# A change to a kernel

A Trainium2 kernel in Tile for eight cores. Each change is traced through the code before it is run; then its result is given, and at the end why.

## The inputs

From the reference program:

~~~python
kernel_name = 'mk_conv_preact_d2_conv_nchw384_ee4bc8'
~~~

The reference program's inputs, by name, type and shape, before any split over the cores:

~~~text
x: bfloat16 [16, 384, 32, 32]
L0_conv_qkv_w: bfloat16 [1152, 384]
L0_conv_proj_w: bfloat16 [384, 384]
L0_conv_proj_b: bfloat16 [384]
L1_conv_Wf: bfloat16 [384, 384]
L1_conv_bf: bfloat16 [384]
L1_conv_Wv: bfloat16 [384, 384]
L1_conv_bv: bfloat16 [384]
L1_conv_Wp: bfloat16 [384, 384]
L1_conv_bp: bfloat16 [384]
L1_conv_sim_alpha: bfloat16 [1]
L1_conv_sim_beta: bfloat16 [1]
~~~

## The kernel

This version passes the check below. Parts that the changes do not touch are left out, as marked.

~~~python
import concourse.bass as bass
import concourse.tile as tile
from concourse import mybir
from concourse.libnrt import (
    PhysicalAddress,
    get_dma_mask_from_physical,
    logical_to_physical_core_id,
)
BF = mybir.dt.bfloat16
F32 = mybir.dt.float32
AF = mybir.ActivationFunctionType
AL = mybir.AluOpType
AX = mybir.AxisListType
ET = mybir.EngineType
CORES = 8
P = 128
C = 384
KT = 3
N = 1024
HN = 512
HD0 = 32
SCALE = HD0 ** -0.5
EPS_GN = 1e-5
EPS2 = 1e-24
ALL = [list(range(CORES))]
def input_shard_spec():
    return {"x": (("core_a", "core_b"), None, None, None)}
def _phys(arm, rank):
    return logical_to_physical_core_id(
        arm.logical - arm.logical % CORES + rank, arm.node_id_4, trn_type="TRN2"
    )
def _bc(ap, axis, n):
    a = ap.unsqueeze(axis)
    shape = list(a.shape)
    shape[axis] = n
    return a.to_broadcast(shape)
class K:
    pass
def kernel(tc, ins, outs):
    nc = tc.nc
    out = outs[0]
    from contextlib import ExitStack
    with ExitStack() as keep, ExitStack() as es:
        _body(tc, nc, ins, out, keep, es)
class Step:
    def __init__(self, fn, pe=0, dve=0, need=0, gap=0, due=None, cols=None):
        self.cols = int(pe * 1.9) if cols is None else cols
        self.fn, self.pe, self.dve, self.need, self.gap, self.due = fn, pe, dve, need, gap, due
class Banks:
    def __init__(self, pool):
        self.pool, self.ids, self.pos = pool, [7], 0
    def use(self, ids):
        self.ids, self.pos = list(ids), 0
    def swap(self, old):
        b = self.ids[self.pos % len(self.ids)]
        rest = [self.ids[(self.pos + 1 + i) % len(self.ids)] for i in range(len(self.ids) - 1)]
        self.use(rest + ([] if old is None else [old]))
        return b
    def _next(self, dtype):
        b = self.ids[self.pos % len(self.ids)]
        self.pos += 1
        w = HN if dtype == F32 else 2 * HN
        return self.pool.tile([P, w], dtype, name=f"b{b}_{w}", offset=b * 2048)
    def full(self, dtype=F32):
        return self._next(dtype)
    def small(self, dtype=F32):
        return self._next(dtype)
class SafeBanks(Banks):
    def __init__(self, pool):
        self.pool = pool
    def _next(self, dtype):
        w = HN if dtype == F32 else 2 * HN
        return self.pool.tile([P, w], dtype, name=f"safe_{w}")
def _body(tc, nc, ins, out, keep, es):
# ... lines 75 to 82 left out
    bk = Banks(psum)
# ... lines 84 to 86 left out
    V, A, G, T = nc.vector, nc.scalar, nc.gpsimd, nc.tensor
    g = G
    rounds = []
    for idx, kind in enumerate(("whole", "half", "half")):
        r = K()
        r.idx, r.half, r.safe = idx, kind == "half", False
        r.nch = 1 if r.half else 2
        rounds.append(r)
    last = rounds[-1]
    def load_x(r):
        r.x = x3.tile([P, KT, N], BF, name="x")
# ... lines 98 to 114 left out
    wq3 = [d2.tile([P, KT, HN], BF, name="xn1"), d2.tile([P, KT, HN], BF, name="xn1"),
           d2.tile([P, KT, HN], BF, name="f2")]
# ... lines 117 to 121 left out
    for nm, tag in zip(names, ("f", "f", "y", "y")):
        wn[nm] = d2.tile([P, KT, HN], BF, name=tag)
        nc.sync.dma_start(wn[nm][:, :, 0:C], ins[nm].rearrange("(t p) c -> p t c", p=P))
    def vec(nm, eng):
        b = cp.tile([P, KT], BF, name="b_" + nm)
        with nc.allow_non_contiguous_dma(reason="bias vectors"):
            nc.sync.dma_start(b[:], ins[nm].rearrange("(k p) -> p k", p=P))
        f = cp.tile([P, KT], F32, name="f_" + nm)
        eng.tensor_copy(f[:], b[:])
        return f
    ident = cp.tile([P, P], BF, name="ident")
    V.memset(ident[:], 1.0)
    g.affine_select(
        out=ident[:], in_=ident[:], compare_op=AL.is_equal, fill=0.0, base=0,
        pattern=[[-1, P]], channel_multiplier=1,
    )
    def band(t, pattern, base, mult, width, value):
        V.memset(t, value)
        g.affine_select(
            out=t, in_=t, compare_op=AL.is_ge, fill=0.0, base=base,
            pattern=pattern, channel_multiplier=mult,
        )
        g.affine_select(
            out=t, in_=t, compare_op=AL.is_ge, fill=0.0, base=width - 1 - base,
            pattern=[[-s, n] for s, n in pattern], channel_multiplier=-mult,
        )
    neghalf = cp.tile([P, 32], F32, name="neghalf")
    V.memset(neghalf[:], -0.5)
    ind = cp.tile([P, KT, 32], F32, name="ind")
    band(ind[:], [[P, KT], [-12, 32]], 0, 1, 12, 1.0 / 12.0)
    indT = cp.tile([32, C], F32, name="indT")
    band(indT[:], [[1, C]], 0, -12, 12, 1.0)
    wqkvT = cp.tile([P, KT, 9 * P], BF, name="wqkvT")
    wT = {nm: cp.tile([P, KT, C], BF, name="T_" + nm) for nm in wn}
    pjT, wfT, wvT, wpT = (wT[n] for n in names)
    def tr_w(jobs, act=False):
        ps = bk.full(BF)
        for b, (src, _) in enumerate(jobs):
            for k in range(KT):
                T.transpose(
                    ps[:, b * HN + k * P : b * HN + (k + 1) * P], src[:, k * P : (k + 1) * P], ident[:]
                )
        for b, (_, dst) in enumerate(jobs):
            (A.copy if act else V.tensor_copy)(
                dst, ps[:, b * HN : b * HN + C].rearrange("p (k c) -> p k c", k=KT)
            )
    def tr_qkv(ts, act):
        tr_w([(wq3[t // 3][:, t % 3, 0:C], wqkvT[:, :, t * P : (t + 1) * P]) for t in ts], act)
    def group_aggr(st, nchunk):
        mv = sp.tile([P, KT, 2], F32, name="mv")
        for k in range(KT):
            V.bn_aggr(mv[:, k, :], st[:, k, 0:nchunk, :].rearrange("p n s -> p (n s)"))
        sq = sp.tile([P, KT], F32, name="sq")
        V.tensor_tensor(sq[:], mv[:, :, 0], mv[:, :, 0], op=AL.mult)
        V.tensor_tensor(mv[:, :, 1], mv[:, :, 1], sq[:], op=AL.add)
        return mv
    def group_stats(mv):
        ps = bk.small()
        for k in range(KT):
            T.matmul(
                ps[0:32, 0:2], lhsT=ind[:, k, :], rhs=mv[:, k, :], start=k == 0, stop=k == KT - 1
            )
        gs = sp.tile([32, 2], F32, name="gs")
        V.tensor_copy(gs[:], ps[0:32, 0:2])
        return gs
    def group_rstd(gs, on_pool=True):
        sq = sp.tile([32, 1], F32, name="gsq")
        V.tensor_tensor(sq[:], gs[:, 0:1], gs[:, 0:1], op=AL.mult)
        gr = sp.tile([32, 2], F32, name="gr")
        V.tensor_copy(gr[:, 0:1], gs[:, 0:1])
        va = sp.tile([32, 1], F32, name="va")
        V.scalar_tensor_tensor(va[:], gs[:, 1:2], EPS_GN, sq[:], op0=AL.add, op1=AL.subtract)
        if on_pool:
            g.tensor_tensor(gr[:, 1:2], va[:], neghalf[0:32, 0:1], op=AL.pow)
            return gr
        I32 = mybir.dt.int32
        y = sp.tile([32, 1], F32, name="gy")
        a = sp.tile([32, 1], F32, name="ga")
# ... lines 200 to 210 left out
    def group_coeffs(gr):
        ps = bk.small()
        for k in range(KT):
            T.matmul(
                ps[:, 2 * k : 2 * k + 2], lhsT=indT[:, k * P : (k + 1) * P], rhs=gr[:],
                start=True, stop=True,
            )
        co = sp.tile([P, KT, 2], F32, name="co")
        V.tensor_copy(co[:], ps[:, 0 : 2 * KT].rearrange("p (k s) -> p k s", k=KT))
        return co
    def bn1(r, k, h):
        if k + h == 0:
            r.st = sp.tile([P, KT, 2, 6], F32, name="st")
        if True:
            V.bn_stats(r.st[:, k, h, :], r.x[:, k, h * HN : (h + 1) * HN])
    def gn1m(r):
        r.mv = group_aggr(r.st, 2)
    def gn1a(r):
        r.gs = group_stats(r.mv)
    def gn1b(r):
        r.gr = group_rstd(r.gs)
    def gn1c(r):
        r.co = group_coeffs(r.gr)
    def xn1(r, k, eng):
        if k == 0:
            r.xn = d2.tile([P, KT, N], BF, name="xn")
        eng.tensor_scalar(
            r.xn[:, k, :], r.x[:, k, :], r.co[:, k, 0:1], r.co[:, k, 1:2],
            op0=AL.subtract, op1=AL.mult,
        )
    def alloc_qkv(r):
        h = "h" if r.half else ""
        pl = d2 if r.half else l1
        r.q = pl.tile([P, KT, r.nch * HN], BF, name="q" + h)
        r.k = x3.tile([P, KT, N], BF, name="k")
        r.v = x3.tile([P, 8, 12, 33], BF, name="v")
        g.memset(r.v[:, :, :, 32:33], 1.0)
        r.on = [None] * r.nch
        r.o = [None] * r.nch
    def qk_proj(r, dst, wt, t, ch, act=False):
        ps = bk.full()
        for k in range(KT):
            T.matmul(
                ps[:], lhsT=wqkvT[:, k, wt * P : (wt + 1) * P],
                rhs=r.xn[:, k, ch * HN : (ch + 1) * HN], start=k == 0, stop=k == KT - 1,
            )
        (A.copy if act else V.tensor_copy)(dst()[:, t, ch * HN : (ch + 1) * HN], ps[:])
    def v_proj(r, mt):
        ps = bk.full()
        for k in range(KT):
            T.matmul(
                ps[:, 0:C], lhsT=r.xn[:, k, mt * P : (mt + 1) * P],
                rhs=wqkvT[:, k, 6 * P : 9 * P], start=k == 0, stop=k == KT - 1,
            )
        V.tensor_copy(r.v[:, mt, :, 0:32], ps[:, 0:C].rearrange("p (h d) -> p h d", h=12))
    FULL = lambda fn, gap=0, due=None: Step(fn, 790, 690, 1, gap, due)
    def qstep(r, t, c):
        return FULL(lambda: qk_proj(r, lambda: r.q, t, t, c), 0, r.first + 24 * t + 96 * c)
    def kstep(r, t, c):
        return FULL(
            lambda: qk_proj(r, lambda: r.k, 3 + t, t, c), 0, r.first + 24 * t + 12 * c
        )
    def vstep(r, m):
        return Step(lambda: v_proj(r, m), 600, 560, 1, 0, r.first + 3 * m + (12 if r.idx == 0 else 4))
# ... lines 275 to 278 left out
            Step(lambda: gn1m(r), 0, 600, 0, 0), Step(lambda: gn1a(r), 80, 150, 1, 2),
            Step(lambda: gn1b(r), 0, 250, 0, 0), Step(lambda: gn1c(r), 80, 100, 1, 3),
        ]
        c += [Step(lambda k=k: xn1(r, k, V), 0, 450, 0, 0) for k in range(KT)]
        c += [Step(lambda: alloc_qkv(r))]
        q0 = qstep(r, 0, 0)
        q0.gap = 2
        c += [q0, kstep(r, 0, 0), kstep(r, 0, 1)]
        c += [vstep(r, m) for m in range(8)]
        for t in (1, 2):
            c += [qstep(r, t, 0), kstep(r, t, 0), kstep(r, t, 1)]
        return c
    rcall = cp.tile([P, 16, 12], F32, name="rcall")
    ogrp = K()
    ogrp.n, ogrp.id = 0, None
    def pv(r, ch, gi, m, i, pt, pi):
        if m == 0 and i == 0:
            b = bk.swap(ogrp.id)
            ogrp.id = b
            ogrp.bank = psum.tile([P, HN], F32, name=f"o_ps{b}", offset=b * 2048)
            ogrp.t = ogrp.bank[:, 0:396].rearrange("p (n h d) -> p n h d", n=4, h=3)
        for nt in range(4):
            T.matmul(
                ogrp.t[:, nt, i, :], lhsT=pt[:, pi, nt * P : (nt + 1) * P],
                rhs=r.v[:, m, 3 * gi + i, :], start=m == 0 and i == 0 and nt == 0,
                stop=m == 7, skip_group_check=True,
            )
        if m == 7 and i == 2:
            if gi == 0:
                r.on[ch] = x3.tile([P, 4, C], BF, name="on")
            rc = rcall[:, ogrp.n, :].rearrange("p (n h) -> p n h", n=4)
            ogrp.n += 1
            V.reciprocal(rc, ogrp.t[:, :, :, 32])
            V.tensor_tensor(
                r.on[ch][:, :, gi * 96 : (gi + 1) * 96].rearrange("p n (h d) -> p n h d", h=3),
                ogrp.t[:, :, :, 0:32], _bc(rc, 3, 32), op=AL.mult,
            )
    def warm(n):
        for _ in range(n):
            T.matmul(
                ogrp.bank[:, 396:512], lhsT=ident[:], rhs=wqkvT[:, 0, 0:116], start=False,
                stop=True, skip_group_check=True,
            )
    def o_tr(r, ch, cts, act=False):
        if 0 in cts:
            r.o[ch] = d2.tile([P, KT, HN], BF, name="o")
        ps = bk.full(BF)
        for b, ct in enumerate(cts):
            for nt in range(4):
                T.transpose(
                    ps[:, b * HN + nt * P : b * HN + (nt + 1) * P],
                    r.on[ch][:, nt, ct * P : (ct + 1) * P], ident[:],
                )
        n = len(cts)
        (A.copy if act else V.tensor_copy)(
            r.o[ch][:, cts[0] : cts[0] + n, :].rearrange("p c n -> p (c n)"), ps[:, 0 : n * HN]
        )
    def proj_res(r, ch, ot):
        if ot == 0:
            if ch == 0:
                r.x1 = [None] * r.nch
                r.st2 = sp.tile([P, KT, 2, 6], F32, name="st")
            r.x1[ch] = (d2 if ch == 0 else l1).tile([P, KT, HN], BF, name=f"x1_{ch}")
        ps = bk.full()
        for k in range(KT):
            T.matmul(
                ps[:], lhsT=pjT[:, k, ot * P : (ot + 1) * P],
                rhs=r.o[ch][:, k, :], start=k == 0, stop=k == KT - 1,
            )
        V.scalar_tensor_tensor(
            r.x1[ch][:, ot, :], ps[:], pb[:, ot : ot + 1], r.x[:, ot, ch * HN : (ch + 1) * HN],
            op0=AL.add, op1=AL.add,
        )
    def bn2(r, ch, ot):
        V.bn_stats(r.st2[:, ot, ch, :], r.x1[ch][:, ot, :])
    def gn2m(r):
        r.mv2 = group_aggr(r.st2, r.nch)
    def gn2a(r):
        r.gs2 = group_stats(r.mv2)
        if r.half:
            gs = r.gs2
            r.peer = sp.tile([32, 2], F32, name="peer")
            with tc.collective(
                replica_groups=ALL, shared_outs=[r.peer[:]], sems=1, alternate_barrier_sems=True
            ) as cc:
                (recv,) = cc.sems
                for arm in tc.SwitchCoreId([ET.Pool]):
                    rank = arm.logical % CORES
                    tgt = _phys(arm, rank ^ 1)
                    pa = PhysicalAddress.from_phys(tgt)
                    mask = get_dma_mask_from_physical(arm.pa.phys, tgt)
                    low = mask & -mask
                    cc.remote_dma(
                        r.peer[:], gs[:], remote_sem=recv, pid=pa.pnc, routing_id=pa.rid,
                        dma_engine_mask=low,
                    )
                cc.wait_inc(recv, 1, acquire=[r.peer[:]])
    def gn2b(r):
        gs = r.gs2
        if r.half:
            av = sp.tile([32, 2], F32, name="av")
            V.tensor_tensor(av[:], gs[:], r.peer[:], op=AL.add)
            gs = sp.tile([32, 2], F32, name="gs")
            V.tensor_scalar(gs[:], av[:], 0.5, None, op0=AL.mult)
        r.gr2 = group_rstd(gs, on_pool=r is last)
    def gn2c(r):
        r.co2 = group_coeffs(r.gr2)
    def l1_chain(r, ch, fast=False):
        s = K()
        S = []
        x1 = lambda: r.x1[ch]
        def norm2(k):
            if k == 0:
                s.xn = d2.tile([P, KT, HN], BF, name="xn1")
            V.tensor_scalar(
                s.xn[:, k, :].rearrange("p (f w h) -> p w f h", f=2, w=16),
                x1()[:, k, :].rearrange("p (w f h) -> p w f h", f=2, w=16),
                r.co2[:, k, 0:1], r.co2[:, k, 1:2], op0=AL.subtract, op1=AL.mult,
            )
        def pooled(k):
            if k == 0:
                s.xs = d2.tile([P, KT, 32], F32, name="xs")
                s.xp = d2.tile([P, KT, 32], BF, name="xp")
            v = x1()[:, k, :].rearrange("p (a w f h b) -> p f a h w b", a=4, w=4, f=2, b=4)
            for f in range(2):
                V.tensor_reduce(
                    s.xs[:, k, f * 16 : (f + 1) * 16].rearrange("p (a h) -> p a h", a=4),
                    v[:, f], axis=AX.XY, op=AL.add,
                )
        def pooled2():
            V.tensor_scalar(s.xs[:], s.xs[:], 1.0 / 16.0, None, op0=AL.mult)
            for k in range(KT):
                V.tensor_scalar(
                    s.xs[:, k, :], s.xs[:, k, :], r.co2[:, k, 0:1], r.co2[:, k, 1:2],
                    op0=AL.subtract, op1=AL.mult,
                )
            V.tensor_copy(s.xp[:], s.xs[:])
        def pooled_mm():
            ps = bk.small()
            for gi in range(4):
                for ct in range(KT):
                    T.matmul(
                        ps[:, ct * 32 + gi * 8 : ct * 32 + gi * 8 + 8],
                        lhsT=s.xT[:, gi, ct * P : (ct + 1) * P], rhs=pm[:], start=True, stop=True,
                    )
            s.xs = d2.tile([P, KT, 32], F32, name="xs")
            s.xp = d2.tile([P, KT, 32], BF, name="xp")
            v = ps[:, 0:96].rearrange("p (k m) -> p k m", k=KT)
            V.tensor_copy(s.xp[:], v)
            V.tensor_copy(s.xs[:], v)
        def fproj(dt):
            if dt == 0:
                s.f = d2.tile([P, KT, HN], BF, name="f")
                s.f2 = d2.tile([P, KT, HN], BF, name="f2")
            ps = bk.full()
            for k in range(KT):
                T.matmul(
                    ps[:], lhsT=wfT[:, k, dt * P : (dt + 1) * P], rhs=s.xn[:, k, :],
                    start=k == 0, stop=k == KT - 1,
                )
            if fast:
                A.activation(s.f[:, dt, :], ps[:], AF.Identity, bias=bf_[:, dt : dt + 1])
                V.tensor_tensor(s.f2[:, dt, :], s.f[:, dt, :], s.f[:, dt, :], op=AL.mult)
            else:
                V.tensor_scalar(s.f[:, dt, :], ps[:], bf_[:, dt : dt + 1], None, op0=AL.add)
                g.tensor_tensor(s.f2[:, dt, :], s.f[:, dt, :], s.f[:, dt, :], op=AL.mult)
        def xtr(g2):
            if g2 == 0:
                s.xT = d2.tile([P, 4, C], BF, name="xT")
            ps = bk.full(BF)
            for b in range(2):
                gi = 2 * g2 + b
                for k in range(KT):
                    T.transpose(
                        ps[:, b * HN + k * P : b * HN + (k + 1) * P],
                        s.xn[:, k, gi * P : (gi + 1) * P], ident[:],
                    )
            (A.copy if fast else V.tensor_copy)(
                s.xT[:, 2 * g2 : 2 * g2 + 2, :],
                ps[:].rearrange("p (b n) -> p b n", b=2)[:, :, 0:C],
            )
        def centers():
            ps = bk.small()
            for dt in range(KT):
                for k in range(KT):
                    T.matmul(
                        ps[:, dt * 32 : dt * 32 + 32], lhsT=wfT[:, k, dt * P : (dt + 1) * P],
                        rhs=s.xp[:, k, :], start=k == 0, stop=k == KT - 1,
                    )
            s.cen = d2.tile([P, KT, 32], F32, name="cen")
            V.tensor_tensor(
                s.cen[:], ps[:, 0:96].rearrange("p (k m) -> p k m", k=KT), _bc(bf_[:], 2, 32),
                op=AL.add,
            )
            s.c2 = d2.tile([P, KT, 32], F32, name="c2")
            V.tensor_tensor(s.c2[:], s.cen[:], s.cen[:], op=AL.mult)
        def norms():
            ps = bk.small()
            for k in range(KT):
                T.matmul(
                    ps[0:8, 32:64], lhsT=hm32[:, k, :], rhs=s.c2[:, k, :], start=k == 0, stop=k == KT - 1
                )
            for gi in range(4):
                for k in range(KT):
                    T.matmul(
                        ps[:, gi * 8 : gi * 8 + 8], lhsT=s.f2[:, k, gi * P : (gi + 1) * P],
                        rhs=hmb[:, k, :], start=k == 0, stop=k == KT - 1,
                    )
            s.nq = sp.tile([P, 64], F32, name="nq")
            V.memset(s.nq[:, 32:64], 1.0)
            V.tensor_scalar(s.nq[0:8, 32:64], ps[0:8, 32:64], EPS2, None, op0=AL.max)
            V.tensor_scalar(s.nq[:, 0:32], ps[:, 0:32], EPS2, None, op0=AL.max)
        def newton(it):
            I32 = mybir.dt.int32
            if it == 0:
                s.ny = sp.tile([P, 64], F32, name="ny")
                s.na = sp.tile([P, 64], F32, name="na")
                V.tensor_scalar(
                    s.na[:].bitcast(I32), s.nq[:].bitcast(I32), 1, None, op0=AL.logical_shift_right
                )
                V.tensor_scalar(
                    s.ny[:].bitcast(I32), s.na[:].bitcast(I32), -1.0, float(0x5F3759DF),
                    op0=AL.mult, op1=AL.add,
                )
            else:
                V.scalar_tensor_tensor(s.na[:], s.ny[:], -0.5, s.ny[:], op0=AL.mult, op1=AL.mult)
                V.tensor_tensor(s.na[:], s.na[:], s.nq[:], op=AL.mult)
                V.scalar_tensor_tensor(s.ny[:], s.na[:], 1.5, s.ny[:], op0=AL.add, op1=AL.mult)
            if it == 3:
                s.rt, s.rcn = s.ny[:, 0:32], s.ny[0:8, 32:64]
        def centers2():
            ps = bk.small()
            for k in range(KT):
                T.matmul(
                    ps[:, k * 32 : k * 32 + 32], lhsT=hmT[:, k * P : (k + 1) * P], rhs=s.rcn,
                    start=True, stop=True,
                )
            cen = d2.tile([P, KT, 2, 16], F32, name="cenn")
            V.tensor_tensor(
                cen[:].rearrange("p k f m -> p (k f m)"), s.cen[:].rearrange("p k m -> p (k m)"),
                ps[:, 0:96], op=AL.mult,
            )
            s.cbd = d2.tile([P, KT, 2, 8, 16], BF, name="cbd")
            for k in range(KT):
                (V if fast else g).tensor_tensor(
                    s.cbd[:, k], _bc(cen[:, k], 2, 8), _bc(_bc(hm32[:, k, :], 1, 2), 3, 16),
                    op=AL.mult,
                )
        v3 = lambda t: t[:].rearrange("p (a m) -> p a m", m=16)
        def sims():
            ps = bk.full()
            for gi in range(4):
                for k in range(KT):
                    T.matmul(
                        ps[:, gi * P : (gi + 1) * P], lhsT=s.f[:, k, gi * P : (gi + 1) * P],
                        rhs=s.cbd[:, k, gi // 2].rearrange("p h m -> p (h m)"),
                        start=k == 0, stop=k == KT - 1,
                    )
            s.sg = d2.tile([P, HN], F32, name="sg")
            V.tensor_tensor(v3(s.sg), v3(ps), _bc(s.rt, 2, 16), op=AL.mult)
        def tanh():
            A.activation(s.sg[:], s.sg[:], AF.Tanh, bias=abh[:, 1:2], scale=abh[:, 0:1])
        def arg1():
            V.tensor_scalar(s.sg[:], s.sg[:], 0.5, 0.5, op0=AL.mult, op1=AL.add)
            s.mx = sp.tile([P, 32], F32, name="mx")
            V.tensor_reduce(s.mx[:], v3(s.sg), axis=AX.X, op=AL.max)
        def arg2():
            s.eq = d2.tile([P, HN], BF, name="eq")
            V.tensor_tensor(v3(s.eq), v3(s.sg), _bc(s.mx[:], 2, 16), op=AL.is_equal)
            s.wr = d2.tile([P, HN], BF, name="wr")
            g.tensor_tensor(v3(s.wr), v3(s.eq), _bc(ramp[:], 1, 32), op=AL.mult)
        def arg3():
            s.wm = sp.tile([P, 32], F32, name="wm")
            V.tensor_reduce(s.wm[:], v3(s.wr), axis=AX.X, op=AL.max)
        def arg4():
            V.tensor_tensor(v3(s.eq), v3(s.wr), _bc(s.wm[:], 2, 16), op=AL.is_equal)
            s.w = d2.tile([P, 4, P], BF, name="w")
            g.tensor_tensor(
                s.w[:].rearrange("p g (h m) -> p (g h) m", m=16), v3(s.eq), _bc(s.mx[:], 2, 16),
                op=AL.mult,
            )
        def wtrans():
            ps = bk.small(BF)
            for gi in range(4):
                T.transpose(ps[:, gi * P : (gi + 1) * P], s.w[:, gi, :], ident[:])
            s.wt = d2.tile([P, HN], BF, name="wt")
            (A.copy if fast else V.tensor_copy)(s.wt[:], ps[:, 0:HN])
        def xagg(cts):
            if 0 in cts:
                s.xa = d2.tile([P, KT, 2 * P], BF, name="xa")
# ... lines 569 to 584 left out
            for b, ct in enumerate(cts):
                for f in range(2):
                    V.tensor_tensor(
                        s.xa[:, ct, f * P : (f + 1) * P].rearrange("p (h m) -> p h m", h=8),
                        ps[:, (2 * b + f) * P : (2 * b + f + 1) * P].rearrange("p (h m) -> p h m", h=8),
                        _bc(s.xs[:, ct, f * 16 : f * 16 + 16], 1, 8), op=AL.add,
                    )
            if len(cts) == 1:
                s1 = sp.tile([P, 2], F32, name="s1")
                V.tensor_scalar(s1[:], ps[:, 256:258], 1.0, None, op0=AL.add)
                s.ri = sp.tile([P, 2], F32, name="ri")
                V.reciprocal(s.ri[:], s1[:])
        def agg(dts):
            if 0 in dts:
                s.abd = d2.tile([P, KT, 2 * P], BF, name="abd")
            ps = bk.full()
            for b, dt in enumerate(dts):
                for k in range(KT):
                    T.matmul(
                        ps[:, b * 256 : (b + 1) * 256], lhsT=wvT[:, k, dt * P : (dt + 1) * P],
                        rhs=s.xa[:, k, :], start=k == 0, stop=k == KT - 1,
                    )
            v4 = lambda t: t.rearrange("p (f h m) -> p f h m", f=2, h=8)
            for b, dt in enumerate(dts):
                V.tensor_tensor(
                    v4(s.abd[:, dt, :]), v4(ps[:, b * 256 : (b + 1) * 256]),
                    _bc(_bc(hmb[:, dt, :], 1, 2), 3, 16), op=AL.mult,
                )
        def gmat(f):
# ... lines 614 to 616 left out
            for k in range(KT):
                T.matmul(
                    ps[:, 0:C], lhsT=s.abd[:, k, f * P : (f + 1) * P], rhs=wpT[:, k, :],
                    start=k == 0, stop=k == KT - 1,
                )
            s.gs[f] = d2.tile([P, C], BF, name="gs_")
            V.scalar_tensor_tensor(
                s.gs[f][:], ps[:, 0:C], s.ri[:, f : f + 1], bvg[:], op0=AL.mult, op1=AL.add
            )
        def outp(ot):
            if ot == 0:
                s.y = d2.tile([P, KT, HN], BF, name="y")
            ps = bk.full()
            for f in range(2):
                T.matmul(
                    ps[:, f * 256 : (f + 1) * 256], lhsT=s.gs[f][:, ot * P : (ot + 1) * P],
                    rhs=s.wt[:, f * 256 : (f + 1) * 256], start=True, stop=True,
                )
            vw = lambda t, f: t[:, ot, :].rearrange("p (w f h) -> p f w h", f=2, w=16)[:, f]
            for f in range(2):
                V.scalar_tensor_tensor(
                    vw(s.y, f), ps[:, f * 256 : (f + 1) * 256].rearrange("p (w h) -> p w h", w=16),
                    bp_[:, ot : ot + 1], vw(x1(), f), op0=AL.add, op1=AL.add,
                )
        def sims_f(f):
            if f == 0:
                s.sg = d2.tile([P, HN], F32, name="sg")
                s.eq = d2.tile([P, HN], BF, name="eq")
                s.wr = d2.tile([P, HN], BF, name="wr")
                s.w = d2.tile([P, 4, P], BF, name="w")
                s.wt = d2.tile([P, HN], BF, name="wt")
                s.mx = sp.tile([P, 32], F32, name="mx")
                s.wm = sp.tile([P, 32], F32, name="wm")
                s.xa = d2.tile([P, KT, 2 * P], BF, name="xa")
                s.abd = d2.tile([P, KT, 2 * P], BF, name="abd")
                s.ri = sp.tile([P, 2], F32, name="ri")
                s.gs = [None, None]
            ps = bk.full()
            for j in range(2):
                gi = 2 * f + j
                for k in range(KT):
                    T.matmul(
                        ps[:, j * P : (j + 1) * P], lhsT=s.f[:, k, gi * P : (gi + 1) * P],
                        rhs=s.cbd[:, k, f].rearrange("p h m -> p (h m)"),
                        start=k == 0, stop=k == KT - 1,
                    )
            sl = slice(f * 256, (f + 1) * 256)
            V.tensor_tensor(
                hv(s.sg[:, sl]), hv(ps[:, 0:256]), _bc(s.rt[:, f * 16 : f * 16 + 16], 2, 16),
                op=AL.mult,
            )
            A.activation(s.sg[:, sl], s.sg[:, sl], AF.Tanh, bias=abh[:, 1:2], scale=abh[:, 0:1])
        hv = lambda t: t.rearrange("p (a m) -> p a m", m=16)
        def args_f(f):
            sl, sm = slice(f * 256, (f + 1) * 256), slice(f * 16, f * 16 + 16)
            sg, eq, wr = hv(s.sg[:, sl]), hv(s.eq[:, sl]), hv(s.wr[:, sl])
            V.tensor_scalar(s.sg[:, sl], s.sg[:, sl], 0.5, 0.5, op0=AL.mult, op1=AL.add)
            V.tensor_reduce(s.mx[:, sm], sg, axis=AX.X, op=AL.max)
            V.tensor_tensor(eq, sg, _bc(s.mx[:, sm], 2, 16), op=AL.is_equal)
            V.tensor_tensor(wr, eq, _bc(ramp[:], 1, 16), op=AL.mult)
            V.tensor_reduce(s.wm[:, sm], wr, axis=AX.X, op=AL.max)
            V.tensor_tensor(eq, wr, _bc(s.wm[:, sm], 2, 16), op=AL.is_equal)
            V.tensor_tensor(
                hv(s.w[:, 2 * f : 2 * f + 2, :].rearrange("p g n -> p (g n)")), eq,
                _bc(s.mx[:, sm], 2, 16), op=AL.mult,
            )
        def agg_f(f):
            ps = bk.full()
            for ct in range(KT):
                for j in range(2):
                    T.matmul(
                        ps[:, ct * P : (ct + 1) * P],
                        lhsT=s.xT[:, 2 * f + j, ct * P : (ct + 1) * P], rhs=s.w[:, 2 * f + j, :],
                        start=j == 0, stop=j == 1,
                    )
            for j in range(2):
                T.matmul(
                    ps[:, C : C + 1], lhsT=s.w[:, 2 * f + j, :], rhs=ones1[:],
                    start=j == 0, stop=j == 1,
                )
            fs = slice(f * P, (f + 1) * P)
            v4 = lambda t: t.rearrange("p k (h m) -> p k h m", h=8)
            V.tensor_tensor(
                v4(s.xa[:, :, fs]), v4(ps[:, 0:C].rearrange("p (k n) -> p k n", k=KT)),
                _bc(s.xs[:, :, f * 16 : f * 16 + 16], 2, 8), op=AL.add,
            )
            pt = bk.full(BF)
            for j in range(2):
                T.transpose(pt[:, j * P : (j + 1) * P], s.w[:, 2 * f + j, :], ident[:])
            A.copy(s.wt[:, f * 256 : (f + 1) * 256], pt[:, 0:256])
            p2 = bk.full()
            for dt in range(KT):
                for k in range(KT):
                    T.matmul(
                        p2[:, dt * P : (dt + 1) * P], lhsT=wvT[:, k, dt * P : (dt + 1) * P],
                        rhs=s.xa[:, k, fs], start=k == 0, stop=k == KT - 1,
                    )
            V.tensor_tensor(
                v4(s.abd[:, :, fs]), v4(p2[:, 0:C].rearrange("p (k n) -> p k n", k=KT)),
                _bc(hmb[:], 3, 16), op=AL.mult,
            )
            s1 = sp.tile([P, 1], F32, name="s1f")
            V.tensor_scalar(s1[:], ps[:, C : C + 1], 1.0, None, op0=AL.add)
            V.reciprocal(s.ri[:, f : f + 1], s1[:])
            gmat(f)
        def outp_f(ot):
            if ot == 0:
                s.y = d2.tile([P, KT, HN], BF, name="y")
            ps = bk.full()
            vw = lambda t, f: t[:, ot, :].rearrange("p (w f h) -> p f w h", f=2, w=16)[:, f]
            for f in range(2):
                o = ps[:, f * 256 : (f + 1) * 256]
                T.matmul(
                    o.rearrange("p (w h) -> p w h", w=16), lhsT=ident[:], rhs=vw(x1(), f),
                    start=True, stop=False,
                )
                T.matmul(
                    o, lhsT=s.gs[f][:, ot * P : (ot + 1) * P], rhs=s.wt[:, f * 256 : (f + 1) * 256],
                    start=False, stop=True,
                )
            for f in range(2):
                o = ps[:, f * 256 : (f + 1) * 256].rearrange("p (w h) -> p w h", w=16)
                if ot == 1:
                    V.tensor_scalar(vw(s.y, f), o, bp_[:, ot : ot + 1], None, op0=AL.add)
                else:
                    A.activation(vw(s.y, f), o, AF.Identity, bias=bp_[:, ot : ot + 1])
        pool_steps = [Step(lambda k=k: pooled(k), 0, 700) for k in range(KT)]
        if fast:
            S += [Step(lambda k=k: norm2(k)) for k in range(KT)] + [Step(pooled2)]
            S += [Step(centers)]
            S += [Step(lambda d=d: fproj(d)) for d in range(KT)]
            S += [Step(norms)] + [Step(lambda i=i: newton(i)) for i in range(4)] + [Step(centers2)]
            S += [Step(lambda f=f: sims_f(f)) for f in range(2)]
            S += [Step(lambda q=q: xtr(q)) for q in range(2)]
            S += [Step(lambda: args_f(0)), Step(lambda: agg_f(0))]
            S += [Step(lambda: args_f(1)), Step(lambda: agg_f(1))]
            S += [Step(lambda o=o: outp_f(o)) for o in range(KT)]
            S += [Step(lambda: send(r, ch, s))]
            return pool_steps, S
        S += [Step(lambda k=k: norm2(k), 0, 400) for k in range(KT)]
        S += [FULL(lambda d=d: fproj(d), 1 if d == 0 else 0) for d in range(KT)]
        S[3:3] = [Step(lambda: xtr(0), 400, 550, 1, 1, cols=0), Step(lambda: xtr(1), 400, 550, 1, cols=0)]
        S += [Step(pooled_mm, 300, 200, 1, cols=96)]
        S += [Step(centers, 230, 350, 1, 1), Step(norms, 410, 250, 1, 1, cols=96)]
        S += [Step(lambda i=i: newton(i), 0, 450 if i == 0 else 700, 0, 1) for i in range(4)]
# ... lines 762 to 777 left out
    def send(r, ch, s):
        pieces = [(k, k + 1) for k in range(KT)] if r is last else [(0, KT)]
        lands = [
            nc.dram_tensor(f"land_{r.idx}_{ch}_{a}", [CORES, P, (b - a) * HN], BF) for a, b in pieces
        ]
        of = out.rearrange("b (k p) h w -> b p k (h w)", p=P)
        def dst(rank, a, b):
            pair, half = rank // 2, rank % 2
            if r.half:
                n, c = 4 * pair + 1 + r.idx, half
            else:
                n, c = 4 * pair + half, ch
            return of[n, :, a:b, c * HN : (c + 1) * HN]
        def dst2(par, k):
            n, c = (1 + r.idx, par) if r.half else (par, ch)
            return of[n::4, :, k, c * HN : (c + 1) * HN].rearrange("b p n -> p b n")
        for a, b in pieces:
            nc.sync.dma_start(dst(0, a, b), s.y[:, a:b, :])
        with tc.collective(
            replica_groups=ALL, shared_outs=[t[:, :, :] for t in lands], sems=len(pieces),
            alternate_barrier_sems=True,
        ) as cc:
            for arm in tc.SwitchCoreId([ET.Pool, ET.SP]):
# ... lines 801 to 826 left out
    def send_all(r, ch, s):
        every = gp.tile([P, CORES, KT * HN], BF, name="every")
        with tc.collective(
            replica_groups=ALL, shared_outs=[every[:]], sems=1, alternate_barrier_sems=True
        ) as cc:
            (recv,) = cc.sems
# ... lines 833 to 844 left out
    def guard_local():
        lo = cp.tile([P, 192], BF, name="lo")
        rc = rcall[:].rearrange("p a b -> p (a b)")
        V.tensor_scalar(lo[:], rc, 1e-30, None, op0=AL.is_ge)
        V.scalar_tensor_tensor(lo[:], rc, 1e20, lo[:], op0=AL.is_le, op1=AL.mult)
        okp = sp.tile([P, 1], F32, name="okp")
        V.tensor_reduce(okp[:], lo[:], axis=AX.X, op=AL.min)
        late_consts.okp = okp
    def guard_exchange():
        ps = bk.small()
        okb = sp.tile([P, 1], BF, name="okb")
        V.tensor_copy(okb[:], late_consts.okp[:])
        T.matmul(ps[0:1, 0:1], lhsT=okb[:], rhs=ones1[:], start=True, stop=True)
        mine = cp.tile([1, 1], F32, name="mine")
        V.tensor_copy(mine[:], ps[0:1, 0:1])
        every = cp.tile([1, CORES, 1], F32, name="evok")
        with tc.collective(
            replica_groups=ALL, shared_outs=[every[:]], sems=1, alternate_barrier_sems=True
        ) as cc:
            (recv,) = cc.sems
# ... lines 865 to 871 left out
        bad = cp.tile([1, 1], mybir.dt.int32, name="bad")
        g.tensor_scalar(bad[:], ev[:, 0:1], -1.0, float(CORES * P), op0=AL.mult, op1=AL.add)
        late_consts.bad = bad
    def safe_attn(r, ch):
        r.on[ch] = x3.tile([P, 4, C], BF, name="on")
        for nt in range(4):
            n0 = ch * HN + nt * P
            for hd in range(12):
                j, t = 32 * (hd % 4), hd // 4
                sps = psum.tile([P, N], F32, name="ssafe")
                for mh in range(2):
                    T.matmul(
                        sps[:, mh * HN : (mh + 1) * HN], lhsT=r.q[j : j + 32, t, n0 : n0 + P],
                        rhs=r.k[j : j + 32, t, mh * HN : (mh + 1) * HN], start=True, stop=True,
                    )
                mx = sp.tile([P, 1], F32, name="smx")
                V.tensor_reduce(mx[:], sps[:], axis=AX.X, op=AL.max)
                nm = sp.tile([P, 1], F32, name="snm")
                V.tensor_scalar(nm[:], mx[:], -SCALE, None, op0=AL.mult)
                pr = pp.tile([P, N], BF, name="psafe")
                A.activation(pr[:], sps[:], AF.Exp, bias=nm[:], scale=SCALE)
                tp = psum.tile([P, N], BF, name="tsafe")
                for m in range(8):
                    T.transpose(tp[:, m * P : (m + 1) * P], pr[:, m * P : (m + 1) * P], ident[:])
                pt = pp.tile([P, N], BF, name="ptsafe")
                A.copy(pt[:], tp[:])
                ops = psum.tile([P, HN], F32, name="osafe")
# ... lines 899 to 903 left out
                rc = sp.tile([P, 1], F32, name="src")
# ... lines 905 to 908 left out
    def safe_round(idx):
        r = K()
        r.idx, r.half, r.safe, r.nch, r.first = idx, False, True, 2, 0
        load_x(r)
        for k in range(KT):
# ... lines 914 to 947 left out
    )
    bk.use([7, 6, 3, 4, 5])
    for k in range(KT):
        for h in range(2):
            bn1(r0, k, h)
    alloc_qkv(r0)
    for ts in ((0, 3), (6, 7), (8, 1), (4,)):
        tr_qkv(ts, True)
    gn1m(r0)
    gn1a(r0)
    gn1b(r0)
    gn1c(r0)
    for k in range(KT):
        xn1(r0, k, V)
    qk_proj(r0, lambda: r0.q, 0, 0, 0, act=True)
    qk_proj(r0, lambda: r0.k, 3, 0, 0)
    late_consts = K()
    hm32 = cp.tile([P, KT, 8], F32, name="hm32")
    hmb = cp.tile([P, KT, 8], BF, name="hmb")
    hmT = cp.tile([8, C], F32, name="hmT")
    ones1 = cp.tile([P, 1], BF, name="ones1")
    ramp = cp.tile([P, 16], BF, name="ramp")
    bvg = cp.tile([P, C], F32, name="bvg")
    abh = cp.tile([P, 2], F32, name="abh")
    ab = cp.tile([P, 2], BF, name="ab")
# ... lines 973 to 979 left out
    pm = cp.tile([P, 8], BF, name="pm")
    pm32 = cp.tile([P, 8], F32, name="pm32")
    for a in range(2):
        V.tensor_reduce(
            pm32[:, 4 * a : 4 * a + 4],
            ident[:, 64 * a : 64 * a + 64].rearrange("p (w h b) -> p h w b", w=4, b=4),
            axis=AX.XY, op=AL.add,
        )
# ... lines 988 to 995 left out
    def mk_bvg():
        bvbd = d2.tile([P, KT, 8, 16], BF, name="abd")
# ... lines 998 to 1019 left out
        def __init__(self, steps, start, then=None):
            self.steps, self.at, self.then = list(steps), start, then
            if self.steps:
                self.at += self.steps[0].gap
        def take(self, slot):
            st = self.steps.pop(0)
            st.chain = self
            if self.steps:
                self.at = slot + self.steps[0].gap
            return st
    s0 = [kstep(r0, 0, 1)] + [vstep(r0, m) for m in range(8)]
    s0 += [kstep(r0, 1, 0), qstep(r0, 1, 0), kstep(r0, 1, 1)]
    s0 += [Step(lambda: tr_qkv((2, 5), False), 400, 650, 1, cols=0)]
    s0 += [kstep(r0, 2, 0), qstep(r0, 2, 0), kstep(r0, 2, 1)]
    s0 += [qstep(r0, t, 1) for t in range(KT)]
# ... lines 1035 to 1061 left out
        for ot in range(KT):
# ... lines 1063 to 1074 left out
    BUDGET, WARM = (760, 1450), 900
    spent_pe = spent_dve = 0.0
    bk.use([5, 7, 6])
    def start_l1(rr):
        for c in range(rr.nch):
            chains.append(Chain(l1_chain(rr, c), cur[0] + 1 + 2 * c))
# ... lines 1081 to 1096 left out
    for si, (u0, us) in enumerate(slots):
# ... lines 1098 to 1102 left out
        s1 = psum.tile([P, HN], F32, name="s1", offset=2 * 2048)
        sb = 3 * (si % 2)
        s2 = psum.tile([P, 2, HN], F32, name=f"s2_{sb}", offset=sb * 2048)
        for p, (r, ch, gi, m, i) in enumerate(us):
            hd = 3 * gi + i
            j, t = 32 * (hd % 4), hd // 4
            T.matmul(
                s2[:, p - 1, :] if p else s1[:], lhsT=r.k[j : j + 32, t, m * P : (m + 1) * P],
                rhs=r.q[j : j + 32, t, ch * HN : (ch + 1) * HN], start=True, stop=True,
            )
        p1 = pp.tile([P, 1, HN], BF, name="p1")
        A.activation(p1[:, 0], s1[:], AF.Exp, scale=SCALE)
        p2 = pp.tile([P, 2, HN], BF, name="p2")
        A.activation(p2[:], s2[:], AF.Exp, scale=SCALE)
        lag = 4 if si < 4 else 2
        for p, u in enumerate(us):
            pvq.append((si + lag, (*u, p2, p - 1) if p else (*u, p1, 0)))
        cols = used = 0
        spent_pe = max(spent_pe - BUDGET[0], -900)
        spent_dve = max(spent_dve - BUDGET[1] + debt[0], -1500)
        debt[0] = 0
        picks = []
        for c in list(chains):
            while (
                c.steps and c.at <= si
                and used + c.steps[0].need <= (1 if hold[0] == si - 1 else 2)
                and (c.steps[0].pe == 0 or spent_pe < (2000 if early else 300))
                and (c.steps[0].dve == 0 or spent_dve < (2000 if early else 600))
            ):
                st = c.take(si)
                picks.append(st)
                used += st.need
                cols += st.cols
                spent_pe += st.pe
                spent_dve += st.dve
        pvs(si)
        for st in picks:
            if st.need:
                st.fn()
        for st in picks:
            if not st.need:
                st.fn()
        for c in list(chains):
            if not c.steps and c.then is not None:
                c.then()
        chains = [c for c in chains if c.steps]
        if si > 8 and cols + prev_cols < WARM:
            add = min(10, (WARM - cols - prev_cols + 115) // 116)
            warm(add)
            cols += 116 * add
        prev_cols = cols
    man.close()
    while pvq:
        pv(*pvq.pop(0)[1])
    rest = [st for c in chains for st in c.steps]
    bk.use([7, 5, 0, 1, 2, 3, 4])
    r = last
    pools, chain = l1_chain(r, 0, fast=True)
    o_tr(r, 0, (2,), act=True)
    r.x1 = [d2.tile([P, KT, HN], BF, name="x1_0")]
    r.st2 = sp.tile([P, KT, 2, 6], F32, name="st")
    pss = []
    for ot in range(KT):
        ps = bk.full()
        pss.append(ps)
        T.matmul(ps[:], lhsT=ident[:], rhs=r.x[:, ot, 0:HN], start=True, stop=False)
        for k in range(2):
            T.matmul(
                ps[:], lhsT=pjT[:, k, ot * P : (ot + 1) * P], rhs=r.o[0][:, k, :],
                start=False, stop=False,
            )
    for ot in range(KT):
        ps = pss[ot]
        T.matmul(
            ps[:], lhsT=pjT[:, 2, ot * P : (ot + 1) * P], rhs=r.o[0][:, 2, :], start=False, stop=True
        )
        A.activation(r.x1[0][:, ot, :], ps[:], AF.Identity, bias=pb[:, ot : ot + 1])
        bn2(r, 0, ot)
    gn2m(r)
    gn2a(r)
    chain = pools + [Step(lambda: gn2b(r)), Step(lambda: gn2c(r))] + chain
    chain[22:22] = [Step(guard_local), Step(guard_exchange)]
    while chain or rest:
        for q in (chain, rest):
            if q:
                q.pop(0).fn()
    bad = nc.values_load(
        late_consts.bad[0:1, 0:1],
        skip_runtime_bounds_check_because="the value is only compared with 0",
    )
    es.close()
    with tc.If(bad != 0):
        with ExitStack() as es2:
            pool = lambda name, bufs: es2.enter_context(tc.sbuf_pool(name=name, bufs=bufs))
            pp, x3, d2, l1 = pool("probs2", 2), pool("x32", 1), pool("d22", 2), pool("l1s2", 1)
            sp, gp = pool("small2", 2), pool("gather", 1)
            psum = es2.enter_context(tc.psum_pool(name="ps2", bufs=1))
            bk = SafeBanks(psum)
            for idx in range(2):
                safe_round(idx)
~~~

## The check

Each version is built for the chip and then run in the instruction-level simulator with its race detector on. The run must end, and the outputs must be finite and agree with the reference within bounds. A version can fail by a data race, a semaphore race, a deadlock, NaN or inf, wrong values, a read of memory that it has not written, or a refusal by the build. The simulator fills memory that was never written with NaN and refuses most reads of bytes that still belong to an earlier tile. Tile gives a tile its slot at its first write; tiles of one tag take their slots in the order in which the code first writes them, while other ready work may be reordered; a deadlock over slots is found when the kernel is built.

## Change 1, to the kernel above

~~~diff
--- before.py
+++ after.py
@@ -319,6 +319,15 @@
                 ogrp.bank[:, 396:512], lhsT=ident[:], rhs=wqkvT[:, 0, 0:116], start=False,
                 stop=True, skip_group_check=True,
             )
+    def warm_on(t, n):
+        if t.dtype != BF:
+            t = t.bitcast(BF)
+        w = min(116, t.shape[1])
+        for _ in range(n):
+            T.matmul(
+                ogrp.bank[:, 396 : 396 + w], lhsT=ident[:], rhs=t[:, 0:w], start=False,
+                stop=True, skip_group_check=True,
+            )
     def o_tr(r, ch, cts, act=False):
         if 0 in cts:
             r.o[ch] = d2.tile([P, KT, HN], BF, name="o")
@@ -439,6 +448,7 @@
             if fast:
                 A.activation(s.f[:, dt, :], ps[:], AF.Identity, bias=bf_[:, dt : dt + 1])
                 V.tensor_tensor(s.f2[:, dt, :], s.f[:, dt, :], s.f[:, dt, :], op=AL.mult)
+                warm_on(s.f[:, dt, :], 2)
             else:
                 V.tensor_scalar(s.f[:, dt, :], ps[:], bf_[:, dt : dt + 1], None, op0=AL.add)
                 g.tensor_tensor(s.f2[:, dt, :], s.f[:, dt, :], s.f[:, dt, :], op=AL.mult)
@@ -504,6 +514,8 @@
                 V.scalar_tensor_tensor(s.na[:], s.ny[:], -0.5, s.ny[:], op0=AL.mult, op1=AL.mult)
                 V.tensor_tensor(s.na[:], s.na[:], s.nq[:], op=AL.mult)
                 V.scalar_tensor_tensor(s.ny[:], s.na[:], 1.5, s.ny[:], op0=AL.add, op1=AL.mult)
+            if fast:
+                warm_on(s.ny[:], 6)
             if it == 3:
                 s.rt, s.rcn = s.ny[:, 0:32], s.ny[0:8, 32:64]
         def centers2():
@@ -665,16 +677,22 @@
                 hv(s.sg[:, sl]), hv(ps[:, 0:256]), _bc(s.rt[:, f * 16 : f * 16 + 16], 2, 16),
                 op=AL.mult,
             )
+            warm_on(s.sg[:, sl], 4)
             A.activation(s.sg[:, sl], s.sg[:, sl], AF.Tanh, bias=abh[:, 1:2], scale=abh[:, 0:1])
+            warm_on(s.sg[:, sl], 4)
         hv = lambda t: t.rearrange("p (a m) -> p a m", m=16)
         def args_f(f):
             sl, sm = slice(f * 256, (f + 1) * 256), slice(f * 16, f * 16 + 16)
             sg, eq, wr = hv(s.sg[:, sl]), hv(s.eq[:, sl]), hv(s.wr[:, sl])
             V.tensor_scalar(s.sg[:, sl], s.sg[:, sl], 0.5, 0.5, op0=AL.mult, op1=AL.add)
             V.tensor_reduce(s.mx[:, sm], sg, axis=AX.X, op=AL.max)
+            warm_on(s.mx[:, sm], 10)
             V.tensor_tensor(eq, sg, _bc(s.mx[:, sm], 2, 16), op=AL.is_equal)
+            warm_on(s.eq[:, sl], 3)
             V.tensor_tensor(wr, eq, _bc(ramp[:], 1, 16), op=AL.mult)
+            warm_on(s.wr[:, sl], 3)
             V.tensor_reduce(s.wm[:, sm], wr, axis=AX.X, op=AL.max)
+            warm_on(s.wm[:, sm], 10)
             V.tensor_tensor(eq, wr, _bc(s.wm[:, sm], 2, 16), op=AL.is_equal)
             V.tensor_tensor(
                 hv(s.w[:, 2 * f : 2 * f + 2, :].rearrange("p g n -> p (g n)")), eq,
@@ -700,6 +718,7 @@
                 v4(s.xa[:, :, fs]), v4(ps[:, 0:C].rearrange("p (k n) -> p k n", k=KT)),
                 _bc(s.xs[:, :, f * 16 : f * 16 + 16], 2, 8), op=AL.add,
             )
+            warm_on(s.xa[:, 0, fs], 2)
             pt = bk.full(BF)
             for j in range(2):
                 T.transpose(pt[:, j * P : (j + 1) * P], s.w[:, 2 * f + j, :], ident[:])
@@ -715,6 +734,7 @@
                 v4(s.abd[:, :, fs]), v4(p2[:, 0:C].rearrange("p (k n) -> p k n", k=KT)),
                 _bc(hmb[:], 3, 16), op=AL.mult,
             )
+            warm_on(s.abd[:, 0, fs], 4)
             s1 = sp.tile([P, 1], F32, name="s1f")
             V.tensor_scalar(s1[:], ps[:, C : C + 1], 1.0, None, op0=AL.add)
             V.reciprocal(s.ri[:, f : f + 1], s1[:])
@@ -1155,7 +1175,7 @@
     while pvq:
         pv(*pvq.pop(0)[1])
     rest = [st for c in chains for st in c.steps]
-    bk.use([7, 5, 0, 1, 2, 3, 4])
+    bk.use([b for b in (7, 6, 5, 0, 1, 2, 3, 4) if b != ogrp.id])
     r = last
     pools, chain = l1_chain(r, 0, fast=True)
     o_tr(r, 0, (2,), act=True)
@@ -1178,8 +1198,11 @@
         )
         A.activation(r.x1[0][:, ot, :], ps[:], AF.Identity, bias=pb[:, ot : ot + 1])
         bn2(r, 0, ot)
+        warm_on(r.x1[0][:, ot, :], 8)
     gn2m(r)
     gn2a(r)
+    warm_on(r.gs2[:], 0)
+    warm_on(r.st2[:, 0].rearrange("p n s -> p (n s)"), 40)
     chain = pools + [Step(lambda: gn2b(r)), Step(lambda: gn2c(r))] + chain
     chain[22:22] = [Step(guard_local), Step(guard_exchange)]
     while chain or rest:
~~~

### Trace

1. The diff, hunk by hunk.
 - `warm_on(t, n)` is new: a non-BF operand is bitcast to BF, `w = min(116, t.shape[1])`, then n matmuls into `ogrp.bank[:, 396 : 396 + w]` with `start=False`.
 - `fproj`, fast branch: 2 on `s.f[:, dt, :]`.
 - `newton`: 6 on `s.ny` (F32, 64 columns) when fast.
 - `sims_f`: 4 on `s.sg[:, sl]` before the Tanh and 4 after it.
 - `args_f`: on `s.mx`, `s.eq`, `s.wr`, `s.wm` slices.
 - `agg_f`: 2 on `s.xa[:, 0, fs]`, 4 on `s.abd[:, 0, fs]`.
 - Tail: `bk.use` becomes all eight banks but `ogrp.id`.
 - Tail loop: 8 on `r.x1[0][:, ot, :]`; after `gn2a`, 0 on `r.gs2[:]` and 40 on `r.st2[:, 0]` flattened.
 No pool tag, semaphore or DRAM buffer is added.

2. Is the output legal? `ogrp.bank` is [P, 512] F32. Columns 396 to 512 are 116 fp32 in one 2 KiB bank. TensorE writes PSUM, lhsT is `ident` (BF [128,128]) and rhs is BF in SBUF after the bitcast. `warm` already writes the same columns with the same flags, and `ogrp.t` covers only columns 0:396, so the sums of `pv` are untouched. Closed by `ogrp.bank[:, 0:396]`.

3. Could another tile own that bank while `warm_on` writes it? In the slot loop banks 0 to 4 serve `s1` (offset 2*2048) and `s2_0`, `s2_3` (banks 0-1 and 3-4). `bk.use([5, 7, 6])` leaves three banks that `swap` rotates, so `ogrp.id` ends as 5, 6 or 7. The tail list drops exactly that id: for id 6 it is 7, 5, 0, 1, 2, 3, 4, the old list. For id 5 or 7 it would be seven other banks. No later `bk.full()` in the tail lands on the bank, since after the slot loop every `pv` call is drained by `while pvq` and no further `swap` is reached. Closed by `if b != ogrp.id`.

4. The last `V.reciprocal` and `V.tensor_tensor` read columns 0:396 while `warm_on` could write 396 on. That is the same bank and would collide on the chip, as the Trainium skill's PSUM page says for two engines in one bank × quadrant. Tile orders same-bank accesses of two engines within one tensor, and both names are views of `ogrp.bank`. It closes.

5. The tail's BF operands. `r.x1[0]` is [P, KT, 512]; `[:, ot, :]` is [P, 512], w = 116, written by the `A.activation` two lines above. `s.f[:, dt, :]` is written by its activation. `s.eq` and `s.wr` slices are 256 wide and written by the preceding op. `s.xa[:, 0, fs]` and `s.abd[:, 0, fs]` are 128 wide, written over all k by the preceding `tensor_tensor`. All the columns read were written first.

6. The F32 operands. `s.ny` becomes 128 BF columns, 116 read, i.e. fp32 columns 0 to 57; `it == 0` writes all 64. `s.sg[:, sl]` becomes 512 columns, 116 read, written by the `tensor_tensor` before. `s.mx[:, sm]` and `s.wm[:, sm]` become 32 columns, written by their reductions. `r.gs2[:]` is [32, 2], becomes 4 columns, and n = 0 issues nothing, so its 32 partitions never meet a 128-row lhsT.

7. What values do those bitcasts give? Low halves of fp32 words are arbitrary 16-bit patterns, so some may be bf16 NaN or inf. They land only in columns 396 and up of `ogrp.bank`, and no printed line reads those columns after this. No output takes them. Whether a NaN there is reported by itself is not shown; this stays a possible E.

8. `r.st2[:, 0].rearrange("p n s -> p (n s)")`: who writes it? The tail makes `r.st2 = sp.tile([P, KT, 2, 6], F32, name="st")`, so `[:, 0]` is [P, 2, 6] and the flat view is [P, 12] F32. The bitcast gives [P, 24] BF, `w = min(116, 24)` = 24, and `rhs=t[:, 0:24]` covers all 48 bytes per partition: chunk 0 (bytes 0 to 23) and chunk 1 (bytes 24 to 47).

9. The writers: the tail calls `bn2(r, 0, ot)` for ot = 0, 1, 2. `bn2` writes `r.st2[:, ot, ch, :]` with ch = 0, thus `[:, 0, 0, :]` for ot 0, then `[:, 1, 0, :]` and `[:, 2, 0, :]`. Nothing writes `[:, 0, 1, :]`. Here `r = last`, which has kind "half", so `r.nch = 1` and no ch = 1 call follows.

10. Does the other reader already touch chunk 1? `gn2m` calls `group_aggr(r.st2, r.nch)`, and that reads `st[:, k, 0:nchunk, :]`, with nchunk = 1. So the passing code stays off chunk 1, and the new read is the first to take it.

11. Could the bytes be held by earlier data legitimately? The tag "st" is shared by the `bn1` and `proj_res` tiles of the earlier rounds. A recycled slot may hold an older tile's chunk 1, but those bytes do not become this tile's by the new tile's partial write. A fresh slot holds the NaN fill. Either way the 24 BF columns include 12 that this tile never wrote, and no scheduling choice supplies a writer. This is met by the first of the 40 matmuls.

12. Order against step 7: this call is traced before the chain, so before `newton`, `sims_f` and `args_f`, though the scheduler may move independent work. `newton` depends on `gn2b`, which needs the exchange, while the `st2` matmul needs only the `bn2` writes. It is thus most likely the first F32 bitcast read to run. The left-out parts (send, gmat, guard_exchange, xagg and others) do not write `r.st2` under any printed name.

13. Forecast: the faults rank as the unwritten chunk 1 of `r.st2`, certain on every schedule, then possible NaN patterns from bitcast words. The bank change and the remaining operands close. A read of memory that was never written, or still belongs to an earlier "st" tile, is the expected first failure.

Verdict before the run: it reads memory that it has not written, or goes out of bounds (chance of passing: 4 in 100).

### Result

The version read memory that it had not written, or went out of bounds.

~~~text
concourse.bass_interp.WorkerFailure: Worker process crashed during simulation: 1 (exit code 1), 2 (exit code 1), 3 (exit code 1), 4 (exit code 1), 5 (exit code 1), 6 (exit code 1), 7 (exit code 1), 8 (exit code 1)
Worker 1 raised RuntimeError: Attempt to read data for sbuf tensor st_6846 (id: 440) accessed memory that's potentially conflicting with
- st_1006 (line 223, id: 115)
(The other workers' errors are in this exception's `raised`, and on stderr.)
~~~

## Trying a fix

Steps 8 to 11 found it. `st_6846` is the tail's `r.st2`; its unwritten `[:, 0, 1, :]` bytes still belong to `st_1006`, an earlier tile of tag `st`. The repair must keep the 40 matmuls on `[:, 0, 0, :]`, which `bn2` writes with `ch` 0.

~~~diff
--- before.py
+++ after.py
@@ -1203,5 +1203,5 @@
     gn2a(r)
     warm_on(r.gs2[:], 0)
-    warm_on(r.st2[:, 0].rearrange("p n s -> p (n s)"), 40)
+    warm_on(r.st2[:, 0, 0, :], 40)
     chain = pools + [Step(lambda: gn2b(r)), Step(lambda: gn2c(r))] + chain
     chain[22:22] = [Step(guard_local), Step(guard_exchange)]
~~~

The new operand is 6 F32 columns, 12 after the bitcast, all written by `bn2(r, 0, 0)`. The output narrows to columns 396:408 and no space is added. The other printed `warm_on` operands are written in full. What remains is a fault hidden so far: bitcast halves can form NaN or inf patterns, which `ident` spreads over unused columns. Nothing printed reads those columns, so a pass is likelier than not. Chance of passing: 77 in 100.

The patched version produced NaN or inf.

~~~text
concourse.bass_interp.WorkerFailure: Worker process crashed during simulation: 1 (exit code 1), 2 (exit code 1), 3 (exit code 1), 4 (exit code 1), 5 (exit code 1), 6 (exit code 1), 7 (exit code 1), 8 (exit code 1)
Worker 1 raised bass_rust.NonfiniteError: st_6846 has 1 nan elements, 0.06510416666666666%
(The other workers' errors are in this exception's `raised`, and on stderr.)
~~~

### A second try, on top of the first

The first fault is gone, and one that it hid now shows, the risk left open in step 7. The message counts 1 NaN in `st_6846` as 0.0651 %, thus 1 of 1536, which is 128 partitions times the 12 BF columns of `r.st2[:, 0, 0, :]` after the bitcast. `t.bitcast(BF)` in `warm_on` splits each fp32 word into two bf16 operands. The high half keeps sign and exponent, so it is finite for a finite word; the low half is mantissa bits, and some patterns read as NaN or inf. The matmul's operand is itself checked, although no output takes its result. The calls on `s.ny`, `s.sg`, `s.mx` and `s.wm` carry the same slip. A repair has to hand over finite operands everywhere, so the helper keeps only the odd BF columns, the high halves.

~~~diff
--- before.py
+++ after.py
@@ -322,5 +322,5 @@
     def warm_on(t, n):
         if t.dtype != BF:
-            t = t.bitcast(BF)
+            t = t.bitcast(BF).rearrange("p (n s) -> p n s", s=2)[:, :, 1]
         w = min(116, t.shape[1])
         for _ in range(n):
~~~

Every F32 operand now passes through the high halves: 6 columns for `st2`, 64 for `ny`, 116 of 256 for `sg`, 16 for `mx` and `wm`. Truncating a finite fp32 word never yields NaN or inf. The start lies 2 bytes into a word, which the Trainium skill's SBUF page allows for bf16. The new risk is the operand's step of two elements and its dependency tracking; a later fault could also still be hidden. Chance of passing: 84 in 100.

The patched version passed the check.

The runs confirm both faults and that the patched version passes; it was not run on a chip. The patch cures them. It gives up chunk 1 and the low halves, so some of the matmuls stream fewer columns: 6 instead of 24 for `st2`, 64 instead of 116 for `s.ny`, 16 instead of 32 for `s.mx` and `s.wm`; those on `s.sg` and on the BF operands stream as many as before. The first try's "must keep" is too strong: another written operand, such as `r.x1[0][:, 2, :]`, would do. No run tested the `s.ny`, `s.sg`, `s.mx` and `s.wm` calls alone.

## Why change 1 failed

The rule is the check's own: a tile's partial write does not make the rest of its slot readable. Before the change `r.nch` protected these lines, since it kept the other reader, `gn2m`, to the chunk that a "half" round fills.

The second rule, also the check's own and shown by the first patched run, is that a matmul's operand has to be finite as the dtype in which it is read, whether or not its result is used. Before the change no printed matmul read an fp32 tile as bf16.

On a chip the stale words would enter only columns 396 to 419 of `ogrp.bank`, which no printed line reads afterwards, so the output would likely be unharmed (not run).

The trace in hindsight. Steps 8 to 10 decided it: 12 fp32 read, 6 written, `nchunk = 1` in the other reader. Step 11 left open whether the bytes were fresh or recycled; the message settles it as an older "st" tile. Step 3's count holds for the other ids too: id 5 gives 7, 6, 0, 1, 2, 3, 4 and id 7 gives 6, 5, 0, 1, 2, 3, 4. Step 7's doubt about NaN from bitcast words is settled: the first patched run stopped on one, and the patched version, which reads the high halves alone, passed. Step 12's statement about left-out lines rests on unseen code.

To carry over. When a new instruction reads a whole slice of a tile, compare the slice with the parts actually written (here the chunks of that round, `nch`), since a tile sized for two chunks may have only one filled. When it reads fp32 words as bf16, ask also what the low halves decode to: finite words do not make finite halves.
